# A change to a kernel

A Trainium2 kernel in raw Bass. Each change is traced through the code before it is run; then its result is given, and at the end why.

## The inputs

From the reference program:

~~~python
kernel_name = 'mk_gnn_preln_d1_gnn_r8_ce48a6'
_drawn_inputs = setup_inputs
def setup_inputs(seed: int=0):
    np.random.seed(seed)
    _w = jnp.asarray
    def _rec_inputs():
        import jax
        import jax.numpy as jnp
        _gk = jax.random.key(seed)
        x = -0.000202 + 1 * jax.random.normal(jax.random.fold_in(_gk, 1), (12500, 128), jnp.float32)
        src = jax.random.randint(jax.random.fold_in(_gk, 2), (400000,), 0, 12500, jnp.int32)
        dst = jax.random.randint(jax.random.fold_in(_gk, 3), (400000,), 0, 12500, jnp.int32)
        _o = jnp.argsort(dst, stable=True)
        src = src[_o]
        dst = dst[_o]
        edge_attr_32 = 0.000196303 + 1.00016 * jax.random.normal(jax.random.fold_in(_gk, 11), (400000, 32), jnp.float32)
        return (x, src, dst, edge_attr_32)
    x, src, dst, edge_attr_32 = _rec_inputs()
    def _L0_gnn_setup():
        import jax, jax.numpy as jnp
        import numpy as np
        N, E = (6250, 100000)
        ND, ED, OD = (128, 32, 128)
        key = jax.random.key(seed)
        ks = jax.random.split(key, 12)
        inp = {'x': jax.random.normal(ks[0], (N, ND), dtype=jnp.float32), 'ei': jax.random.randint(ks[1], (2, E), 0, N, dtype=jnp.int64), 'ea': jax.random.normal(ks[2], (E, ED), dtype=jnp.float32), 'w1': jax.random.normal(ks[3], (2 * ND + ED, OD), dtype=jnp.float32) / np.sqrt(2 * ND + ED), 'b1': jnp.zeros((OD,), dtype=jnp.float32), 'w2': jax.random.normal(ks[4], (OD, OD), dtype=jnp.float32) / np.sqrt(OD), 'b2': jnp.zeros((OD,), dtype=jnp.float32), 'w_ih': jax.random.normal(ks[5], (OD, 3 * ND), dtype=jnp.float32) / np.sqrt(OD), 'b_ih': jnp.zeros((3 * ND,), dtype=jnp.float32), 'w_hh': jax.random.normal(ks[6], (ND, 3 * ND), dtype=jnp.float32) / np.sqrt(ND), 'b_hh': jnp.zeros((3 * ND,), dtype=jnp.float32)}
        return inp
    _L0_gnn_all = _L0_gnn_setup()
    _L0_gnn_in = {k: v for k, v in _L0_gnn_all.items() if k in ('w1', 'b1', 'w2', 'b2', 'w_ih', 'b_ih', 'w_hh', 'b_hh')}
    del _L0_gnn_all
    return {'x': x, 'src': src, 'dst': dst, 'edge_attr_32': edge_attr_32, 'L0_gnn_w1': _L0_gnn_in['w1'], 'L0_gnn_b1': _L0_gnn_in['b1'], 'L0_gnn_w2': _L0_gnn_in['w2'], 'L0_gnn_b2': _L0_gnn_in['b2'], 'L0_gnn_w_ih': _L0_gnn_in['w_ih'], 'L0_gnn_b_ih': _L0_gnn_in['b_ih'], 'L0_gnn_w_hh': _L0_gnn_in['w_hh'], 'L0_gnn_b_hh': _L0_gnn_in['b_hh']}
def setup_inputs(seed=0):
    import zlib
    import numpy as np
    out = dict(_drawn_inputs(seed))
    spreads = {'L0_gnn_b1': (0.0, 0.1),
     'L0_gnn_b2': (0.0, 0.1),
     'L0_gnn_b_ih': (0.0, 0.766),
     'L0_gnn_b_hh': (0.0, 0.8)}
    factors = {}
    for name, (base, spread) in spreads.items():
        noise = np.random.default_rng([zlib.crc32(name.encode()), seed]).standard_normal(out[name].shape)
        drawn = base * np.exp(spread * noise) if base else spread * noise
        out[name] = jnp.asarray(drawn.astype(out[name].dtype))
    for name, factor in factors.items():
        out[name] = (out[name] * factor).astype(out[name].dtype)
    return out
~~~

## The kernel

This version passes the check below. Parts that the changes do not touch are left out, as marked.

~~~python
from contextlib import ExitStack
import concourse.bass as bass
from concourse import mybir
ALU = mybir.AluOpType
ACT = mybir.ActivationFunctionType
AX = mybir.AxisListType
F32 = mybir.dt.float32
I32 = mybir.dt.int32
U8 = mybir.dt.uint8
U16 = mybir.dt.uint16
P = 128
EPS = 1e-05
N = 12500
NT = -(-N // P)
NPAD = NT * P
NB = 7
LOADS_AHEAD = 4
N_ZERO_DVE = N // 3
POOL_FROM = 2
ACT_FROM = 6
BATCHES = NT // NB
TAIL = N - (NT - 1) * P
assert BATCHES % 2 == 0 and BATCHES * NB == NT
E = 400000
T = 5
G = 5
GE = T * P
GROUPS = E // GE
CHUNKS = GROUPS // G
TILES = GROUPS * T
assert CHUNKS * G * GE == E
ED = 32
WB = P - ED
W = WB - 1
BMAX = N - W
GW = P // 4
GBMAX = N - GW
GB = 8
FN = N // CHUNKS
assert FN * CHUNKS == N
LAG = 2
LN = LAG * FN
SETS = ((0, 1, 2), (3, 4))
NSETS = len(SETS)
SET_OF = {s: k for k, members in enumerate(SETS) for s in members}
STARTS = {members[0]: k for k, members in enumerate(SETS)}
ENDS = {members[-1]: k for k, members in enumerate(SETS)}
ONEHOT_PLACE = (0, 1, 2, 0, 1)
AHEAD = 3
PGAP = P + 4
PICKED = (2, 3, 4)
NPICKS = len(PICKED) * P
N_ACT = (40, 40, 40, 40, 40)
N_DVE = (40, 32, 40, 32, 40)
PER_TURN = tuple(a + d for a, d in zip(N_ACT, N_DVE))
FIRST = tuple(sum(PER_TURN[:k]) for k in range(G + 1))
ROOM = max(PER_TURN)
ABREAST = 16
assert FIRST[G] == NPICKS and not any(n % 8 for n in N_ACT + N_DVE)
def turns_of(slot):
    return max(k + 1 for k in range(G) if FIRST[k] < (slot + 1) * P)
def slots_in(turn):
    return range(FIRST[turn] // P, (FIRST[turn + 1] - 1) // P + 1)
def parts_of(n):
    return [(k, min(k + ABREAST, n)) for k in range(0, n, ABREAST)]
SCRATCH = 8192
HT_AT = SCRATCH + P
IN_RANGE = "src holds node indices, 0 to N - 1, and they are made into places in a row of hT"
assert HT_AT + 4 * N <= 2 ** 16
BASE_IN_RANGE = "a window's base is a least node index, and a minimum holds it so that the window ends with the nodes"
D = 128
GATES = 3 * D
ROW = D + 4
def sums_of(k):
    return len(SETS[k]) + 1
def gather_tiles(s):
    return T - 1 if s in PICKED else T
def gnn_kernel(nc, x, src_cols, dst_cols, dst_rows, src_tiles, dst_tiles, ea_t, w1, b1, w2, b2, w_ih, b_ih, w_hh, b_hh, out):
    p_rows = nc.dram_tensor("p_rows", [NPAD, D], F32, kind="Internal").ap()
    base_f_dram = nc.dram_tensor("base_f_dram", [CHUNKS, NSETS], F32, kind="Internal").ap()
    part_f_dram = nc.dram_tensor("part_f_dram", [CHUNKS, G], F32, kind="Internal").ap()
    part_i_dram = nc.dram_tensor("part_i_dram", [CHUNKS, GB], U16, kind="Internal").ap()
    base_i_dram = nc.dram_tensor("base_i_dram", [CHUNKS, NSETS], I32, kind="Internal").ap()
    q_rows = nc.dram_tensor("q_rows", [NPAD, D], F32, kind="Internal").ap()
    pick_dram = nc.dram_tensor("pick_dram", [CHUNKS, NPICKS], U16, kind="Internal").ap()
    sum_rows = nc.dram_tensor("sum_rows", [NPAD, ROW], F32, kind="Internal").ap()
    with ExitStack() as ctx:
        def sb(name, shape, dt=F32):
            return ctx.enter_context(nc.sbuf_tensor(name, shape, dt))
        def sem(name):
            return ctx.enter_context(nc.semaphore(name))
        def sems(name, n):
            return [sem(f"{name}{i}") for i in range(n)]
        hT = sb("hT", [P, NPAD])
        acc = sb("acc", [P, NPAD])
        xt = acc[:, :].rearrange("p (n f) -> p n f", f=D)
        low = sb("low", [P, NPAD])
        deg = low[0:1, :]
        SW = NB * D
        stage = [low[:, k * SW:(k + 1) * SW].rearrange("p (n f) -> p n f", f=D) for k in range(2)]
        at = 2 * SW
        dst_nat = low[0:CHUNKS, at:at + G * GE].bitcast(I32)
        at += G * GE
# ... lines 104 to 109 left out
        wih_sb = low[:, at:at + GATES]
        at += GATES
        xn = [low[:, at + k * NB * D:at + (k + 1) * NB * D] for k in range(2)]
        at += 2 * NB * D
        hT_batch = [low[:, at + k * NB * D:at + (k + 1) * NB * D] for k in range(2)]
        at += 2 * NB * D
        base_i = low[ED:ED + 1, at:at + CHUNKS * NSETS].bitcast(I32)
        at += CHUNKS * NSETS
        part_i = low[ED:ED + 1, at:at + CHUNKS * GB // 2].bitcast(U16)
        at += CHUNKS * GB // 2
        assert at <= NPAD
        picks = low[2 * ED:2 * ED + 1, NPAD - G * ROOM // 2:NPAD].bitcast(U16)
        assert at <= NPAD - G * ROOM // 2
        dst_int = sb("dst_int", [P, G * T], I32)
        dst_rel = sb("dst_rel", [P, G * T])
        rows = sb("rows", [P, G, T, D])
        onehot = sb("onehot", [P, 1 + max(ONEHOT_PLACE), T, GW + GB])
        places = onehot[:, :, :, :].rearrange("p g t w -> p (g t w)")[0:CHUNKS, 0:NPICKS].bitcast(I32)
        short_places = onehot[:, :, :, :].rearrange("p g t w -> p (g t w)")[0:CHUNKS, NPICKS:NPICKS + NPICKS // 2].bitcast(U16)
# ... lines 129 to 132 left out
        node_at = sb("node_at", [P, CHUNKS * NSETS])
        iota_p = sb("iota_p", [P, 1])
        rhs = sb("rhs", [P, NSETS, D])
        h_win = sb("h_win", [P, W])
        w1_dst = sb("w1_dst", [P, D])
        w1_keep = sb("w1_keep", [P, D])
        picked = sb("picked", [P, NPICKS])
        picked_bytes, hT_bytes = picked[:, :].bitcast(U8), hT[:, :].bitcast(U8)
        idx = sb("idx", [P, G, T], I32)
        count = sb("count", [WB, G])
        set_count = sb("set_count", [WB, NSETS])
        ident = sb("ident", [P, P])
        iota_w = sb("iota_w", [P, W])
        w2ih = sb("w2ih", [P, GATES])
        whh_sb = sb("whh_sb", [P, GATES])
        b2_col = sb("b2_col", [P, 1])
        b2ih = sb("b2ih", [1, GATES])
# ... lines 150 to 187 left out
        g_zero = rows[:, 4, 1:3, :].rearrange("p t f -> p (t f)")[:, 0:ROW]
        g_b1, g_one = rhs[0:1, 0, :], lhs[0:1, 0, 0, 0:P]
        g_cols = sb("g_cols", [P, 4])
        g_dstf, g_count, g_isdup, g_outf = (g_cols[:, k:k + 1] for k in range(4))
        ps = ctx.enter_context(nc.psum_tensor("ps", [P, 4096], F32))
        pre_ps = [ps[:, 1024 + k * 1024:1024 + k * 1024 + GE] for k in range(2)]
        seg_ps = ps[:, 3072:3072 + G * GW]
        count_ps = ps[0:1, 3072 + G * GW:3072 + G * GW + W]
        g_dst_ps = ps[:, 0:P]
        gate_ps = ps[:, 3584:3584 + 4 * FN].rearrange("p (g n) -> p g n", g=4)
        back_ps = ps[0:FN, 3584:3584 + D]
        gate_ps1 = ps[0:1, 3584:3584 + P]
        q_ps = ps[0:W, 0:D]
        iota_ps = ps[:, 512:512 + W]
# ... lines 202 to 208 left out
        ident_zeroed, consts_ready, ranges_ready, viol_ready, violT_ready, flag_ready = (sem(n) for n in (
            "ident_zeroed", "consts_ready", "ranges_ready", "viol_ready", "violT_ready", "flag_ready"))
# ... lines 211 to 218 left out
        p_ready, p_copied, p_stored = (sems(n, 2) for n in ("p_ready", "p_copied", "p_stored"))
        dst_rel_ready, ones_set, acc_zeroed, deg_zeroed, iota_kept = (sem(n) for n in (
            "dst_rel_ready", "ones_set", "acc_zeroed", "deg_zeroed", "iota_kept"))
        idx_in, ea_in, dst_row_in, rows_in = (sems(n, G) for n in ("idx_in", "ea_in", "dst_row_in", "rows_in"))
        onehot_ready, lhs_ready, pre_ready = (sems(n, G) for n in ("onehot_ready", "lhs_ready", "pre_ready"))
        summed, message_ready, seg_ready = (sems(n, G) for n in ("summed", "message_ready", "seg_ready"))
        h_win_ready, q_ready, rhs_ready, acc_added, counted = (sems(n, NSETS) for n in (
            "h_win_ready", "q_ready", "rhs_ready", "acc_added", "counted"))
        gates_ready, rz_ready, n_pre_ready, cand_ready, upd_ready, back_ready, out_ready, x_fin_in, stored = (sem(n) for n in (
            "gates_ready", "rz_ready", "n_pre_ready", "cand_ready", "upd_ready", "back_ready", "out_ready", "x_fin_in", "stored"))
        fin_chain = sem("fin_chain")
        picked_dve, picked_act = (sem(n) for n in ("picked_dve", "picked_act"))
        pick_in = sems("pick_in", G)
        src_in, places_ready, places_stored = (sem(n) for n in ("src_in", "places_ready", "places_stored"))
# ... lines 233 to 239 left out
        block = ctx.enter_context(nc.Block())
        def wait(eng, s, value):
            if not (isinstance(value, int) and value <= 0):
                eng.wait_ge(s, value)
        def before(c, s, back):
            c2, s2 = (c, s - back) if s >= back else (c - 1, s - back + G)
            return None if isinstance(c, int) and c2 < 0 else (c2, s2)
        def after(c, s, ahead):
            return (c, s + ahead) if s + ahead < G else (c + 1, s + ahead - G)
        def exists(group):
            return group is not None and not (isinstance(group[0], int) and group[0] >= CHUNKS)
        def onehot_holder(c, s):
            return before(c, s, next(b for b in range(1, G + 1) if ONEHOT_PLACE[(s - b) % G] == ONEHOT_PLACE[s]))
        def set_before(c, k):
            c2, k2 = (c, k - 1) if k else (c - 1, NSETS - 1)
            return None if isinstance(c, int) and c2 < 0 else (c2, k2)
        def over_chunks(eng, body, first=0):
            for c in range(first, LAG + 2):
                body(c)
            with eng.Fori(LAG + 2, CHUNKS - 1) as c:
                body(c)
            body(CHUNKS - 1)
        def finishing(c):
            known = isinstance(c, int)
            return (c - LAG if not known or LAG <= c < CHUNKS else None, c - LAG - 1 if not known or c > LAG else None)
        def over_fin(eng, body):
            body(0)
            with eng.Fori(1, CHUNKS) as n:
                body(n)
        def choose(eng, fast, general):
            eng.wait_ge(flag_ready, 1)
            misfit = eng.value_load(flag_i[0:1, 0:1], min_val=0, max_val=1)
            with eng.If(misfit == 0):
                fast()
            with eng.Else():
                general()
        @block.sync
        def _(sp):
            def load_x(k, par):
                xv = x[0:(NT - 1) * P, :].rearrange("(n p) f -> p n f", p=P)
                sp.dma_start(xt[:, bass.ds(k * NB, NB), :], xv[:, bass.ds(k * NB, NB), :]).then_inc(x_in[par], 16)
            pv = p_rows.rearrange("(n p) f -> p n f", p=P)
            def store(i, par):
                sp.wait_ge(p_copied[par], i + 1)
                sp.dma_start(pv[:, bass.ds((i * 2 + par) * NB, NB), :], stage[par]).then_inc(p_stored[par], 16)
            def load_next(i, par):
                sp.wait_ge(x_in[par], i * 16)
                load_x(i * 2 + par, par)
# ... lines 288 to 308 left out
            def load_indices(c, s):
                wait(sp, rows_in[s], c * (16 * gather_tiles(s)))
                sp.dma_start(idx[:, s, :], src_cols[bass.ds(c * (G * P) + s * P, P), :]).then_inc(idx_in[s], 16)
            for s in range(G):
                load_indices(0, s)
            part = G * GE // LOADS_AHEAD
            def load_ranges(k):
                sp.dma_start(dst_nat[:, k * part:(k + 1) * part], dst_rows[:, k * part:(k + 1) * part]).then_inc(dstn_in, 16)
            store(turns + 0, 0)
            load_ranges(0)
            load_ranges(1)
            store(turns + 0, 1)
            sp.dma_start(rhs[WB:P, :, :], w1[2 * D:2 * D + ED, :].unsqueeze(1).to_broadcast([ED, NSETS, D])).then_inc(weights_in, 16)
            sp.dma_start(rhs[W:WB, :, :], b1.unsqueeze(0).unsqueeze(0).to_broadcast([1, NSETS, D])).then_inc(weights_in, 16)
            store(turns + 1, 0)
            load_ranges(2)
# ... lines 325 to 340 left out
            def load_picks(c, s):
                wait(sp, picked_act, (c - 1) * G + s + 1)
                wait(sp, picked_dve, (c - 1) * G + s + 1)
                sp.dma_start(picks[:, s * ROOM:s * ROOM + PER_TURN[s]],
                             pick_dram[bass.ds(c, 1), FIRST[s]:FIRST[s + 1]]).then_inc(pick_in[s], 16)
            def load_destinations(c):
                wait(sp, dst_rel_ready, c)
                sp.dma_start(dst_int[:], dst_cols[:, bass.ds(c * (G * T), G * T)]).then_inc(dst_in, 16)
            def load_group(c, s):
                wait(sp, lhs_ready[s], c)
                sp.dma_start(dst_row[:, s, :], dst_rows[bass.ds(c, 1), s * GE:(s + 1) * GE].to_broadcast([WB, GE])).then_inc(dst_row_in[s], 16)
                wait(sp, pre_ready[s], c)
                sp.dma_start(lhs[WB:P, s, :, 0:P],
                             ea_t[:, bass.ds(c * (G * GE) + s * GE, GE)].rearrange("f (t p) -> f t p", t=T)).then_inc(ea_in[s], 16)
            def chunk(c):
                for s in range(G):
                    ahead = after(c, s, AHEAD)
                    if exists(ahead):
                        if not (isinstance(ahead[0], int) and ahead[0] == 0):
                            load_indices(*ahead)
                        load_group(*ahead)
                        if not (isinstance(ahead[0], int) and ahead[0] == 0):
                            load_picks(*ahead)
                    if s == 2 and exists((c + 1, 0)):
                        load_destinations(c + 1)
            def fast():
# ... lines 367 to 373 left out
                for par in range(2):
                    sp.wait_ge(p_stored[par], BATCHES // 2 * 16)
                    sp.wait_ge(hT_kept[par], BATCHES // 2)
                sp.dma_start(deg[0:1, 0:N], acc[0:1, 0:N]).then_inc(deg_zeroed, 16)
                sp.wait_ge(ranges_ready, 1)
                sp.wait_ge(w2ih_copied, 2)
                over_chunks(sp, chunk)
            def general():
# ... lines 382 to 387 left out
                with sp.Fori(0, TILES) as t:
                    sp.wait_ge(g_scattered, t * 16 + 16)
                    sp.dma_start(g_src, src_tiles[bass.ds(t, 1), :].rearrange("o p -> p o")).then_inc(g_src_in, 16)
                    sp.dma_start(g_dst, dst_tiles[bass.ds(t, 1), :].rearrange("o p -> p o")).then_inc(g_dst_in, 16)
                    sp.dma_start(lhs[WB:P, 0, 0, 0:P], ea_t[:, bass.ds(t * P, P)]).then_inc(g_ea_in, 16)
                sp.wait_ge(g_scattered, TILES * 16 + 16)
                def load_sums(j):
                    wait(sp, g_sumsT_ready, j)
                    sp.dma_start(g_sum, sum_rows[bass.ds(j * P, P), :]).then_inc(g_sums_in, 16)
                load_sums(0)
                with sp.Fori(1, NT) as j:
                    load_sums(j)
            choose(sp, fast, general)
        @block.gpsimd
        def _(pool):
            nc.gpsimd.memset(ident[:], 0.0).then_inc(ident_zeroed, 1)
            nc.gpsimd.memset(xt[:, NT - 1, :], 0.0).then_inc(pad_zeroed, 1)
            nc.gpsimd.memset(zero_col[:], 0.0)
            nc.gpsimd.iota(iota_w[:], [[1, W]], base=0, channel_multiplier=0, allow_small_or_imprecise_dtypes=True)
            nc.gpsimd.iota(iota_p[:], [[1, 1]], base=0, channel_multiplier=1, allow_small_or_imprecise_dtypes=True)
            nc.gpsimd.iota(floor_c[:], [[1, 1]], base=-FN, channel_multiplier=FN, allow_small_or_imprecise_dtypes=True)
            pool.wait_ge(ident_zeroed, 1)
            nc.gpsimd.affine_select(out=ident[:], in_=ident[:], compare_op=ALU.not_equal, fill=1.0, base=0,
                                    pattern=[[-1, P]], channel_multiplier=1).then_inc(consts_ready, 1)
            def normalise(i, par, first):
                pool.wait_ge(shift_ready[par], i + 1)
                if not first:
                    pool.wait_ge(xT_ready[par], i)
                k = ACT_FROM - POOL_FROM
                xr = acc[:, bass.ds((i * 2 + par) * (NB * D) + POOL_FROM * D, k * D)].rearrange("p (n f) -> p n f", f=D)
                y = xn[par][:, POOL_FROM * D:ACT_FROM * D].rearrange("p (n f) -> p n f", f=D)
                scale, offset = (v[:, par, POOL_FROM:ACT_FROM].unsqueeze(2).to_broadcast([P, k, D]) for v in (rstd, shift))
                nc.gpsimd.tensor_tensor(y, xr, scale, ALU.mult).then_inc(scaled[par], 1)
                pool.wait_ge(scaled[par], i + 1)
                nc.gpsimd.tensor_tensor(y, y, offset, ALU.add).then_inc(xn_pool_ready[par], 1)
            for par in range(2):
                normalise(0, par, True)
# ... lines 425 to 427 left out
            for par in range(2):
                pool.wait_ge(p_stored[par], BATCHES // 2 * 16)
            arrived_reg = pool.alloc_register("indices_arrived")
            def chunk(c):
# ... lines 432 to 435 left out
                for s in range(G):
                    pool.wait_ge(p_stored[1], BATCHES // 2 * 16)
                    pool.wait_ge(idx_in[s], arrived)
                    wait(pool, seg_ready[s], c)
                    for t in range(gather_tiles(s)):
                        pool.indirect_dma_start(
# ... lines 442 to 483 left out
            def deviation(i, par):
                act.wait_ge(aggr_done[par], i + 1)
                nc.scalar.activation(std[:, par, :], mv[:, par, :, 1], ACT.Sqrt, bias=eps_col[:]).then_inc(std_ready[par], 1)
            def normalise(i, par, first):
                act.wait_ge(shift_ready[par], i + 1)
                if not first:
                    act.wait_ge(xT_ready[par], i)
                for t in range(ACT_FROM, NB):
                    last = nc.scalar.activation(xn[par][:, t * D:(t + 1) * D],
                                                acc[:, bass.ds((i * 2 + par) * (NB * D) + t * D, D)], ACT.Identity,
                                                bias=shift[:, par, t:t + 1], scale=rstd[:, par, t:t + 1])
                last.then_inc(xn_act_ready[par], 1)
            def relu_tiles(i, par, first):
                act.wait_ge(xT_ready[par], i + 1)
                if not first:
                    act.wait_ge(p_ready[par], i)
                nc.scalar.activation(hT_batch[par], xT_ps[par], ACT.Relu).then_inc(hT_ready[par], 1)
                nc.scalar.activation(hT[:, bass.ds((i * 2 + par) * (NB * D), NB * D)], xT_ps[par], ACT.Relu).then_inc(hT_kept[par], 1)
            def copy_products(i, par, first):
                act.wait_ge(p_ready[par], i + 1)
                if not first:
                    act.wait_ge(p_stored[par], i * 16)
                nc.scalar.copy(stage[par].rearrange("p n f -> p (n f)"), p_ps[par]).then_inc(p_copied[par], 1)
            def turn(i, first):
                deviation(i, 1)
                normalise(i, 0, False)
                relu_tiles(i - 1, 1, first)
                copy_products(i - 1, 0, first)
                deviation(i + 1, 0)
                normalise(i, 1, False)
                relu_tiles(i, 0, False)
                copy_products(i - 1, 1, first)
# ... lines 516 to 556 left out
            def copy_window(c, k):
                b = nc.values_load(base_i[0:1, bass.ds(c * NSETS + k, 1)], (mybir.EngineType.Activation,), min_val=0, max_val=BMAX,
                                   skip_runtime_bounds_check_because=BASE_IN_RANGE)
                old = set_before(c, k)
                if old:
                    act.wait_ge(q_ready[old[1]], old[0] + 1)
                nc.scalar.copy(h_win[:], hT[:, bass.ds(b, W)]).then_inc(h_win_ready[k], 1)
            def copy_q(c, k):
                act.wait_ge(q_ready[k], c + 1)
                wait(act, pre_ready[SETS[k][-1]], c)
                nc.scalar.copy(rhs[0:W, k, :], q_ps).then_inc(rhs_ready[k], 1)
            def wait_picks(c, s):
                act.wait_ge(pick_in[s], c * 16 + 16)
                for slot in slots_in(s):
                    wait(act, pre_ready[PICKED[slot]], c)
            def load_picks(s, part):
                at = s * ROOM
                _, found = nc.values_load_multi_w_load_instructions(
                    picks[0:1, at + part[0]:at + part[1]], (mybir.EngineType.Activation,),
                    min_val=HT_AT, max_val=HT_AT + 4 * (N - 1), skip_runtime_bounds_check_because=IN_RANGE)
                return found
            def pick_columns(s, part, found):
                for k, place in enumerate(found, FIRST[s] + part[0]):
                    last = nc.scalar.copy(picked_bytes[:, 4 * k:4 * k + 4], hT_bytes[:, bass.ds(place - HT_AT, 4)])
                if part[1] == N_ACT[s]:
                    last.then_inc(picked_act, 1)
            def relu_message(c, s):
                act.wait_ge(summed[s], c + 1)
                m = rows[:, s, 0:gather_tiles(s), :]
                nc.scalar.activation(m, m, ACT.Relu).then_inc(message_ready[s], 1)
                if s in PICKED:
                    nc.scalar.activation(rows[:, s, T - 1, :], pre_ps[s % 2][:, (T - 1) * D:GE], ACT.Relu).then_inc(message_ready[s], 1)
            def load_x_fin(n):
                wait(act, out_ready, n)
                act.dma_start(x_fin[:], x[bass.ds(n * FN, FN), :]).then_inc(x_fin_in, 16)
            def gate_activations(n):
                act.wait_ge(gates_ready, n + 1)
                wait(act, upd_ready, n)
                for g in range(2):
                    last = nc.scalar.activation(rz[:, g, :], gate_ps[:, g, :], ACT.Sigmoid, bias=brz_col[:, g:g + 1])
                last.then_inc(rz_ready, 1)
            def candidate(n):
                act.wait_ge(n_pre_ready, n + 1)
                nc.scalar.activation(cand[:], cand[:], ACT.Tanh, bias=bih_col[:, 2:3]).then_inc(cand_ready, 1)
            def store(n):
                act.wait_ge(out_ready, n + 1)
                act.dma_start(out[bass.ds(n * FN, FN), :], out_fin[:]).then_inc(stored, 16)
# ... lines 604 to 626 left out
            def chunk(c):
                for s in range(G):
                    step(c, s)
            def fin(n):
                load_x_fin(n)
                gate_activations(n)
                candidate(n)
                store(n)
            def finish_last():
                n = CHUNKS - LAG
                act.wait_ge(seg_ready[1], CHUNKS)
                act.dma_start(last_x, x[N - LN:N, :].rearrange("(k p) f -> p k f", p=FN)).then_inc(x_fin_in, 16)
                for g in range(2):
                    act.wait_ge(gates_ready, n + 1 + g)
                    nc.scalar.activation(last_rz[:, g, :], last_ps[g], ACT.Sigmoid, bias=brz_col[:, g:g + 1]).then_inc(rz_ready, 1)
                act.wait_ge(n_pre_ready, n + 1)
                nc.scalar.activation(last_cand, last_cand, ACT.Tanh, bias=bih_col[:, 2:3]).then_inc(cand_ready, 1)
                act.wait_ge(out_ready, n + 1)
                act.dma_start(out[N - LN:N, :].rearrange("(k p) f -> p k f", p=FN), last_out).then_inc(stored, 16)
                act.wait_ge(stored, (n + 1) * 16)
            def fast():
                copy_window(0, 0)
                over_chunks(act, chunk)
                relu_message(CHUNKS - 1, G - 2)
                relu_message(CHUNKS - 1, G - 1)
                n = CHUNKS - LAG - 1
                load_x_fin(n)
                gate_activations(n)
                candidate(n)
                store(n)
                finish_last()
# ... lines 658 to 660 left out
                def q_tile(j):
                    wait(act, g_q_ready, j)
                    nc.scalar.copy(g_bc, hT[:, bass.ds(j * P, P)]).then_inc(g_h_ready, 1)
                    wait(act, g_q_stored, j * 16)
                    act.wait_ge(g_q_ready, j + 1)
                    nc.scalar.copy(g_q, seg_ps[:, 0:D]).then_inc(g_q_copied, 1)
# ... lines 667 to 680 left out
        def _(dve):
            chain = [0]
            def link(ins):
                chain[0] += 1
                ins.then_inc(dve_chain, 1)
                dve.wait_ge(dve_chain, chain[0])
# ... lines 687 to 702 left out
            def scales(i, par, first):
                if not first:
                    dve.wait_ge(xn_pool_ready[par], i)
                dve.wait_ge(std_ready[par], i + 1)
                nc.vector.reciprocal(rstd[:, par, :], std[:, par, :]).then_inc(rstd_done[par], 1)
                dve.wait_ge(rstd_done[par], i + 1)
                nc.vector.scalar_tensor_tensor(out=shift[:, par, :], in0=mv[:, par, :, 0], scalar=-1.0, in1=rstd[:, par, :],
                                               op0=ALU.mult, op1=ALU.mult).then_inc(shift_ready[par], 1)
            def normalise(i, par, first):
                if not first:
                    dve.wait_ge(xT_ready[par], i)
                for t in range(POOL_FROM):
                    last = nc.vector.tensor_scalar(xn[par][:, t * D:(t + 1) * D],
                                                   acc[:, bass.ds((i * 2 + par) * (NB * D) + t * D, D)],
                                                   mv[:, par, t, 0:1], rstd[:, par, t:t + 1], ALU.subtract, ALU.mult)
                last.then_inc(xn_dve_ready[par], 1)
# ... lines 719 to 759 left out
            nc.vector.tensor_scalar(viol[0:CHUNKS, 0:1], viol[0:CHUNKS, 0:1], float(GW - 1), None, ALU.subtract)
            dve.wait_ge(consts_ready, 1)
            link(nc.vector.tensor_tensor(viol[0:CHUNKS, 1:2], floor_c[0:CHUNKS, :], viol[0:CHUNKS, 1:2], ALU.subtract))
            nc.vector.tensor_tensor(viol[0:CHUNKS, 2:3], viol[0:CHUNKS, 0:1], viol[0:CHUNKS, 1:2], ALU.max).then_inc(viol_ready, 1)
            dve.wait_ge(src_in, 16)
            nc.vector.tensor_scalar(short_places, places, 4, HT_AT, ALU.mult, ALU.add).then_inc(places_ready, 1)
            for par in range(2):
                dve.wait_ge(xT_ready[par], BATCHES // 2)
            nc.vector.memset(acc[:, 0:N_ZERO_DVE], 0.0).then_inc(acc_zeroed, 1)
            dve.wait_ge(bias_in, 48)
            nc.vector.tensor_tensor(brz_col[:], bih_col[:, 0:2], bhh_col[:, 0:2], ALU.add)
            dve.wait_ge(base_bc_in, 32)
            dve.wait_ge(base_i_in, 32)
            nc.vector.tensor_scalar(node_at[:], base_bc[:], iota_p[:], None, ALU.add).then_inc(ones_set, 1)
            nc.vector.memset(lhs[2 * ED:WB, :, :, 0:P], 1.0).then_inc(ones_set, 1)
            dve.wait_ge(hT_kept[0], BATCHES // 2)
            nc.vector.tensor_copy(iota_ps, iota_w[:]).then_inc(iota_kept, 1)
            dve.wait_ge(ones_set, 2)
            dve.wait_ge(iota_kept, 1)
            def relative(c):
                dve.wait_ge(dst_in, c * 16 + 16)
                wait(dve, onehot_ready[G - 1], c)
                nc.vector.tensor_tensor(dst_rel[:].rearrange("p (g t) -> p g t", g=G), dst_int[:].rearrange("p (g t) -> p g t", g=G),
                                        part_bc[:, bass.ds(c * G, G)].unsqueeze(2).to_broadcast([P, G, T]),
                                        ALU.subtract).then_inc(dst_rel_ready, 1)
            def build_onehot(c, s):
                user = onehot_holder(c, s)
                if user:
                    dve.wait_ge(seg_ready[user[1]], user[0] + 1)
                dve.wait_ge(dst_rel_ready, c + 1)
                nc.vector.tensor_tensor(onehot[:, ONEHOT_PLACE[s], :, 0:GW],
                                        dst_rel[:, s * T:(s + 1) * T].unsqueeze(2).to_broadcast([P, T, GW]),
                                        iota_ps[:, 0:GW].unsqueeze(1).to_broadcast([P, T, GW]), ALU.is_equal).then_inc(onehot_ready[s], 1)
            def build_lhs(c, s):
                dve.wait_ge(dst_row_in[s], c * 16 + 16)
                wait(dve, pre_ready[s], c)
                wait(dve, counted[SET_OF[s]], c)
                nc.vector.tensor_scalar(lhs[0:W, s, :, 0:P], dst_row[0:W, s, :].rearrange("w (t p) -> w t p", t=T),
                                        node_at[0:W, bass.ds(c * NSETS + SET_OF[s], 1)], 0.0, ALU.is_equal, ALU.add,
                                        accum_out=count[0:W, s:s + 1]).then_inc(lhs_ready[s], 1)
            def sum_counts(c, k):
                members = SETS[k]
                for s in members:
                    dve.wait_ge(lhs_ready[s], c + 1)
                wait(dve, seg_ready[members[-1]], c)
                nc.vector.tensor_reduce(set_count[0:W, k:k + 1], count[0:W, members[0]:members[-1] + 1], AX.X, ALU.add).then_inc(counted[k], 1)
            def wait_picks(c, s):
                dve.wait_ge(pick_in[s], c * 16 + 16)
                for slot in slots_in(s):
                    wait(dve, pre_ready[PICKED[slot]], c)
            def load_picks(s, part):
                at = s * ROOM + N_ACT[s]
                _, found = nc.values_load_multi_w_load_instructions(
                    picks[0:1, at + part[0]:at + part[1]], (mybir.EngineType.DVE,),
                    min_val=HT_AT, max_val=HT_AT + 4 * (N - 1), skip_runtime_bounds_check_because=IN_RANGE)
                return found
            def pick_columns(s, part, found):
                for k, place in enumerate(found, FIRST[s] + N_ACT[s] + part[0]):
                    last = nc.vector.tensor_copy(picked_bytes[:, 4 * k:4 * k + 4], hT_bytes[:, bass.ds(place - HT_AT, 4)])
                if part[1] == N_DVE[s]:
                    last.then_inc(picked_dve, 1)
            def add_pre(c, s):
                k = gather_tiles(s)
                dve.wait_ge(pre_ready[s], c + 1)
                dve.wait_ge(rows_in[s], c * (16 * k) + 16 * k)
                r = rows[:, s, 0:k, :].rearrange("p t f -> p (t f)")
                nc.vector.tensor_tensor(r, r, pre_ps[s % 2][:, 0:k * D], ALU.add).then_inc(summed[s], 1)
            def load_bases(c):
                _, parts = nc.values_load_multi_w_load_instructions(
                    part_i[0:1, bass.ds(c * GB, GB)], (mybir.EngineType.DVE,), min_val=0, max_val=GBMAX,
                    skip_runtime_bounds_check_because=BASE_IN_RANGE)
                _, bases = nc.values_load_multi_w_load_instructions(
                    base_i[0:1, bass.ds(c * NSETS, NSETS)], (mybir.EngineType.DVE,), min_val=0, max_val=BMAX,
                    skip_runtime_bounds_check_because=BASE_IN_RANGE)
                return parts, bases
            def add_segments(c, k, found):
                parts, bases = found
                dve.wait_ge(seg_ready[SETS[k][-1]], c + 1)
                old = set_before(c, k)
                if old:
                    dve.wait_ge(acc_added[old[1]], (old[0] + 1) * sums_of(old[1]))
                for at, s in enumerate(SETS[k]):
                    if at:
                        dve.wait_ge(acc_added[k], c * sums_of(k) + at)
                    part = acc[:, bass.ds(parts[s], GW)]
                    nc.vector.tensor_tensor(part, part, seg_ps[:, s * GW:(s + 1) * GW], ALU.add).then_inc(acc_added[k], 1)
                row = deg[0:1, bass.ds(bases[k], W)]
                nc.vector.tensor_tensor(row, row, count_ps, ALU.add).then_inc(acc_added[k], 1)
            def candidate_pre(n):
                dve.wait_ge(rz_ready, n + 1)
                nc.vector.scalar_tensor_tensor(out=upd[:], in0=gate_ps[:, 3, :], scalar=bhh_col[:, 2:3], in1=rz[:, 0, :],
                                               op0=ALU.add, op1=ALU.mult).then_inc(fin_chain, 1)
                dve.wait_ge(fin_chain, n * 3 + 1)
                nc.vector.tensor_tensor(cand[:], upd[:], gate_ps[:, 2, :], ALU.add).then_inc(n_pre_ready, 1)
            def update(n):
                dve.wait_ge(cand_ready, n + 1)
                h = hT[:, bass.ds(n * FN, FN)]
                nc.vector.tensor_tensor(upd[:], h, cand[:], ALU.subtract).then_inc(fin_chain, 1)
                dve.wait_ge(fin_chain, n * 3 + 2)
                nc.vector.tensor_tensor(upd[:], upd[:], rz[:, 1, :], ALU.mult).then_inc(fin_chain, 1)
                dve.wait_ge(fin_chain, n * 3 + 3)
                nc.vector.tensor_tensor(upd[:], upd[:], cand[:], ALU.add).then_inc(upd_ready, 1)
            def residual(n):
                dve.wait_ge(back_ready, n + 1)
                dve.wait_ge(x_fin_in, n * 16 + 16)
                wait(dve, stored, n * 16)
                nc.vector.tensor_tensor(out_fin[:], x_fin[:], back_ps, ALU.add).then_inc(out_ready, 1)
            def step(c, s, bases):
                n, ending = finishing(c)
# ... lines 869 to 874 left out
                parts, found = parts_of(N_DVE[s]), []
                wait_picks(c, s)
                if s == 1 and old:
                    add_pre(*old)
                    found.append(load_picks(s, parts[0]))
                build_lhs(c, s)
                if s in ENDS:
                    sum_counts(c, ENDS[s])
                found.append(load_picks(s, parts[len(found)]))
                if s != 1 and old:
                    add_pre(*old)
                    found.append(load_picks(s, parts[1]))
                if old:
                    build_onehot(*old)
# ... lines 889 to 900 left out
            def chunk(c):
                bases = None
                for s in range(G):
                    step(c, s, bases)
                    if s == 0 and not (isinstance(c, int) and c == 0):
                        bases = load_bases(c - 1)
            def fin(n):
                candidate_pre(n)
                update(n)
                residual(n)
            def finish_last():
                n = CHUNKS - LAG
                dve.wait_ge(rz_ready, n + 1)
                nc.vector.scalar_tensor_tensor(out=last_upd, in0=last_ps[3], scalar=bhh_col[:, 2:3], in1=last_rz[:, 0, :],
                                               op0=ALU.add, op1=ALU.mult).then_inc(fin_chain, 1)
                dve.wait_ge(fin_chain, n * 3 + 1)
                nc.vector.tensor_tensor(last_cand, last_upd, last_ps[2], ALU.add).then_inc(n_pre_ready, 1)
# ... lines 918 to 950 left out
                    def then(ins):
                        step[0] += 1
                        ins.then_inc(g_chain, 1)
                        dve.wait_ge(g_chain, t * steps + step[0])
# ... lines 955 to 980 left out
        def _(pe):
            pe.wait_ge(consts_ready, 1)
            pe.wait_ge(w1_in, 16)
            def transpose_rows(i, par, first):
                pe.wait_ge(xn_dve_ready[par], i + 1)
                pe.wait_ge(xn_pool_ready[par], i + 1)
                pe.wait_ge(xn_act_ready[par], i + 1)
                if not first:
                    pe.wait_ge(hT_kept[par], i)
                for t in range(NB):
                    last = nc.tensor.transpose(xT_ps[par][:, t * D:(t + 1) * D], xn[par][:, t * D:(t + 1) * D], ident[:])
                last.then_inc(xT_ready[par], 1)
            def products(i, par, first):
                pe.wait_ge(hT_ready[par], i + 1)
                if not first:
                    pe.wait_ge(p_copied[par], i)
                for t in range(NB):
                    last = nc.tensor.matmul(p_ps[par][:, t * D:(t + 1) * D], hT_batch[par][:, t * D:(t + 1) * D], w1_src,
                                            start=True, stop=True)
                last.then_inc(p_ready[par], 1)
# ... lines 1001 to 1027 left out
            def window_product(c, k):
                old = set_before(c, k)
                if old:
                    pe.wait_ge(rhs_ready[old[1]], old[0] + 1)
                pe.wait_ge(h_win_ready[k], c + 1)
                nc.tensor.matmul(q_ps, h_win[:], w1_dst[:], start=True, stop=True).then_inc(q_ready[k], 1)
            def pre_activation(c, s):
                old = before(c, s, {0: 1, 1: 3}.get(s, 2))
# ... lines 1036 to 1038 left out
                pe.wait_ge(rhs_ready[k], c + 1)
                pe.wait_ge(lhs_ready[s], c + 1)
                pe.wait_ge(ea_in[s], c * 16 + 16)
                for t in range(T):
# ... lines 1043 to 1054 left out
            def segment_sums(c, s):
                k = SET_OF[s]
                pe.wait_ge(onehot_ready[s], c + 1)
                pe.wait_ge(message_ready[s], c * 2 + 2 if s in PICKED else c + 1)
                old = set_before(c, k)
                if s in STARTS and old:
                    pe.wait_ge(acc_added[old[1]], (old[0] + 1) * sums_of(old[1]))
                for t in range(T):
                    done = nc.tensor.matmul(seg_ps[:, s * GW:(s + 1) * GW], rows[:, s, t, :], onehot[:, ONEHOT_PLACE[s], t, 0:GW],
                                            start=(t == 0), stop=(t == T - 1))
                if s in ENDS:
                    pe.wait_ge(counted[k], c + 1)
                    done = nc.tensor.transpose(count_ps, set_count[0:W, k:k + 1], ident[0:W, 0:W])
                done.then_inc(seg_ready[s], 1)
            def gates(n):
                if not (isinstance(n, int) and n == 0):
                    wait(pe, out_ready, n)
                a, d, h = (v[:, bass.ds(n * FN, FN)] for v in (acc, deg, hT))
                for g in range(3):
                    cols = slice(g * D, (g + 1) * D)
                    nc.tensor.matmul(gate_ps[:, g, :], w2ih[:, cols], a, start=True, stop=False)
                    last = nc.tensor.matmul(gate_ps[:, g, :], b2ih[0:1, cols], d, start=False, stop=(g == 2))
                    if g < 2:
                        nc.tensor.matmul(gate_ps[:, g, :], whh_sb[:, cols], h, start=False, stop=True)
                nc.tensor.matmul(gate_ps[:, 3, :], whh_sb[:, 2 * D:3 * D], h, start=True, stop=True).then_inc(gates_ready, 1)
            def back(n):
                pe.wait_ge(upd_ready, n + 1)
                nc.tensor.transpose(back_ps, upd[:], ident[:]).then_inc(back_ready, 1)
            def step(c, s):
                n, ending = finishing(c)
# ... lines 1085 to 1096 left out
                if s == 4 and n is not None:
                    pe.wait_ge(acc_added[NSETS - 1], c * sums_of(NSETS - 1))
                    gates(n)
            def chunk(c):
                for s in range(G):
                    step(c, s)
            def fin(n):
                gates(n)
                back(n)
# ... lines 1106 to 1139 left out
                def q_tile(j):
                    pe.wait_ge(g_h_ready, j + 1)
                    wait(pe, g_q_copied, j)
                    nc.tensor.matmul(seg_ps[:, 0:D], g_bc, w1_dst[:], start=True, stop=False)
                    nc.tensor.matmul(seg_ps[:, 0:D], g_one, g_b1, start=False, stop=True).then_inc(g_q_ready, 1)
# ... lines 1145 to 1155 left out
                def transpose_sums(j):
                    pe.wait_ge(g_sums_in, j * 16 + 16)
                    wait(pe, g_sumsT_kept, j)
                    nc.tensor.transpose(seg_ps[:, 0:P], g_sum[:, 0:D], ident[:])
                    nc.tensor.transpose(gate_ps1, g_sum[:, D:D + 1], ident[:]).then_inc(g_sumsT_ready, 1)
# ... lines 1161 to 1166 left out
_OUTS = [((N, D), "float32")]
def kernel(**inputs):
# ... lines 1169 to 1189 left out
    for name, a in laid.items():
        arrays[f"in_{name}_dram"] = a
        args.append(nc.dram_tensor(f"in_{name}_dram", a.shape, _mybir.dt.from_np(a.dtype), kind="ExternalInput").ap())
    for i, (shape, dtype) in enumerate(_OUTS):
        dt = _mybir.dt.from_np(_np.dtype(dtype))
        args.append(nc.dram_tensor(f"out_{i}_dram", shape, dt, kind="ExternalOutput").ap())
# ... lines 1196 to 1199 left out
~~~

## The check

Each version is built for the chip and then run in the instruction-level simulator with its race detector on. The run must end, and the outputs must be finite and agree with the reference within bounds. A version can fail by a data race, a semaphore race, a deadlock, NaN or inf, wrong values, a read of memory that it has not written, or a refusal by the build. The simulator fills memory that was never written with NaN and refuses most reads of bytes that still belong to an earlier tile. The race detector takes semaphore waits and drains, with what follows from them, as order. Queue order serves between TensorE's matmuls and transposes, except in the row-tile case below; on another engine it does not order a compute instruction's write after an earlier compute instruction's read, whatever the distance. It also counts as data races, when nothing orders them, two engines on one PSUM bank and 32-partition quadrant, reads included; two matmuls from different row tiles of one tiling mode into one bank and quadrant; and two Pool instructions in which different Q7 cores both read or both write the same 16 partitions, the cores being counted from each operand's start partition. A wait on an engine's compute instruction covers its earlier compute instructions. Most reads of SBUF or PSUM bytes last written under another tensor's name are refused, padding included.

## Change 1, to the kernel above

~~~diff
--- before.py
+++ after.py
@@ -72,7 +72,7 @@
 GATES = 3 * D
 ROW = D + 4
 def sums_of(k):
-    return len(SETS[k]) + 1
+    return len(SETS[k])
 def gather_tiles(s):
     return T - 1 if s in PICKED else T
 def gnn_kernel(nc, x, src_cols, dst_cols, dst_rows, src_tiles, dst_tiles, ea_t, w1, b1, w2, b2, w_ih, b_ih, w_hh, b_hh, out):
@@ -92,9 +92,9 @@
         def sems(name, n):
             return [sem(f"{name}{i}") for i in range(n)]
         hT = sb("hT", [P, NPAD])
-        acc = sb("acc", [P, NPAD])
+        sums = sb("sums", [P, 2, NPAD])
+        acc, low = sums[:, 0, :], sums[:, 1, :]
         xt = acc[:, :].rearrange("p (n f) -> p n f", f=D)
-        low = sb("low", [P, NPAD])
         deg = low[0:1, :]
         SW = NB * D
         stage = [low[:, k * SW:(k + 1) * SW].rearrange("p (n f) -> p n f", f=D) for k in range(2)]
@@ -113,13 +113,10 @@
         at += 2 * NB * D
         hT_batch = [low[:, at + k * NB * D:at + (k + 1) * NB * D] for k in range(2)]
         at += 2 * NB * D
-        base_i = low[ED:ED + 1, at:at + CHUNKS * NSETS].bitcast(I32)
-        at += CHUNKS * NSETS
-        part_i = low[ED:ED + 1, at:at + CHUNKS * GB // 2].bitcast(U16)
-        at += CHUNKS * GB // 2
         assert at <= NPAD
-        picks = low[2 * ED:2 * ED + 1, NPAD - G * ROOM // 2:NPAD].bitcast(U16)
-        assert at <= NPAD - G * ROOM // 2
+        base_i = sb("base_i", [1, CHUNKS * NSETS], I32)[:, :]
+        part_i = sb("part_i", [1, CHUNKS * GB], U16)[:, :]
+        picks = sb("picks", [1, G * ROOM], U16)[:, :]
         dst_int = sb("dst_int", [P, G * T], I32)
         dst_rel = sb("dst_rel", [P, G * T])
         rows = sb("rows", [P, G, T, D])
@@ -139,8 +136,7 @@
         picked = sb("picked", [P, NPICKS])
         picked_bytes, hT_bytes = picked[:, :].bitcast(U8), hT[:, :].bitcast(U8)
         idx = sb("idx", [P, G, T], I32)
-        count = sb("count", [WB, G])
-        set_count = sb("set_count", [WB, NSETS])
+        ones_col = sb("ones_col", [P, 1])
         ident = sb("ident", [P, P])
         iota_w = sb("iota_w", [P, W])
         w2ih = sb("w2ih", [P, GATES])
@@ -191,8 +187,8 @@
         g_dstf, g_count, g_isdup, g_outf = (g_cols[:, k:k + 1] for k in range(4))
         ps = ctx.enter_context(nc.psum_tensor("ps", [P, 4096], F32))
         pre_ps = [ps[:, 1024 + k * 1024:1024 + k * 1024 + GE] for k in range(2)]
-        seg_ps = ps[:, 3072:3072 + G * GW]
-        count_ps = ps[0:1, 3072 + G * GW:3072 + G * GW + W]
+        seg_ps = ps[:, 3072:3072 + G * 2 * GW]
+        group_ps = seg_ps.rearrange("p (g k n) -> p g k n", g=G, k=2)
         g_dst_ps = ps[:, 0:P]
         gate_ps = ps[:, 3584:3584 + 4 * FN].rearrange("p (g n) -> p g n", g=4)
         back_ps = ps[0:FN, 3584:3584 + D]
@@ -222,8 +218,8 @@
         idx_in, ea_in, dst_row_in, rows_in = (sems(n, G) for n in ("idx_in", "ea_in", "dst_row_in", "rows_in"))
         onehot_ready, lhs_ready, pre_ready = (sems(n, G) for n in ("onehot_ready", "lhs_ready", "pre_ready"))
         summed, message_ready, seg_ready = (sems(n, G) for n in ("summed", "message_ready", "seg_ready"))
-        h_win_ready, q_ready, rhs_ready, acc_added, counted = (sems(n, NSETS) for n in (
-            "h_win_ready", "q_ready", "rhs_ready", "acc_added", "counted"))
+        h_win_ready, q_ready, rhs_ready, acc_added = (sems(n, NSETS) for n in (
+            "h_win_ready", "q_ready", "rhs_ready", "acc_added"))
         gates_ready, rz_ready, n_pre_ready, cand_ready, upd_ready, back_ready, out_ready, x_fin_in, stored = (sem(n) for n in (
             "gates_ready", "rz_ready", "n_pre_ready", "cand_ready", "upd_ready", "back_ready", "out_ready", "x_fin_in", "stored"))
         fin_chain = sem("fin_chain")
@@ -403,6 +399,7 @@
             nc.gpsimd.memset(ident[:], 0.0).then_inc(ident_zeroed, 1)
             nc.gpsimd.memset(xt[:, NT - 1, :], 0.0).then_inc(pad_zeroed, 1)
             nc.gpsimd.memset(zero_col[:], 0.0)
+            nc.gpsimd.memset(ones_col[:], 1.0)
             nc.gpsimd.iota(iota_w[:], [[1, W]], base=0, channel_multiplier=0, allow_small_or_imprecise_dtypes=True)
             nc.gpsimd.iota(iota_p[:], [[1, 1]], base=0, channel_multiplier=1, allow_small_or_imprecise_dtypes=True)
             nc.gpsimd.iota(floor_c[:], [[1, 1]], base=-FN, channel_multiplier=FN, allow_small_or_imprecise_dtypes=True)
@@ -772,10 +769,12 @@
             dve.wait_ge(base_i_in, 32)
             nc.vector.tensor_scalar(node_at[:], base_bc[:], iota_p[:], None, ALU.add).then_inc(ones_set, 1)
             nc.vector.memset(lhs[2 * ED:WB, :, :, 0:P], 1.0).then_inc(ones_set, 1)
+            dve.wait_ge(p_copied[1], BATCHES // 2)
+            nc.vector.memset(seg_ps, 0.0).then_inc(iota_kept, 1)
             dve.wait_ge(hT_kept[0], BATCHES // 2)
             nc.vector.tensor_copy(iota_ps, iota_w[:]).then_inc(iota_kept, 1)
             dve.wait_ge(ones_set, 2)
-            dve.wait_ge(iota_kept, 1)
+            dve.wait_ge(iota_kept, 2)
             def relative(c):
                 dve.wait_ge(dst_in, c * 16 + 16)
                 wait(dve, onehot_ready[G - 1], c)
@@ -793,16 +792,8 @@
             def build_lhs(c, s):
                 dve.wait_ge(dst_row_in[s], c * 16 + 16)
                 wait(dve, pre_ready[s], c)
-                wait(dve, counted[SET_OF[s]], c)
                 nc.vector.tensor_scalar(lhs[0:W, s, :, 0:P], dst_row[0:W, s, :].rearrange("w (t p) -> w t p", t=T),
-                                        node_at[0:W, bass.ds(c * NSETS + SET_OF[s], 1)], 0.0, ALU.is_equal, ALU.add,
-                                        accum_out=count[0:W, s:s + 1]).then_inc(lhs_ready[s], 1)
-            def sum_counts(c, k):
-                members = SETS[k]
-                for s in members:
-                    dve.wait_ge(lhs_ready[s], c + 1)
-                wait(dve, seg_ready[members[-1]], c)
-                nc.vector.tensor_reduce(set_count[0:W, k:k + 1], count[0:W, members[0]:members[-1] + 1], AX.X, ALU.add).then_inc(counted[k], 1)
+                                        node_at[0:W, bass.ds(c * NSETS + SET_OF[s], 1)], None, ALU.is_equal).then_inc(lhs_ready[s], 1)
             def wait_picks(c, s):
                 dve.wait_ge(pick_in[s], c * 16 + 16)
                 for slot in slots_in(s):
@@ -828,12 +819,8 @@
                 _, parts = nc.values_load_multi_w_load_instructions(
                     part_i[0:1, bass.ds(c * GB, GB)], (mybir.EngineType.DVE,), min_val=0, max_val=GBMAX,
                     skip_runtime_bounds_check_because=BASE_IN_RANGE)
-                _, bases = nc.values_load_multi_w_load_instructions(
-                    base_i[0:1, bass.ds(c * NSETS, NSETS)], (mybir.EngineType.DVE,), min_val=0, max_val=BMAX,
-                    skip_runtime_bounds_check_because=BASE_IN_RANGE)
-                return parts, bases
-            def add_segments(c, k, found):
-                parts, bases = found
+                return parts
+            def add_segments(c, k, parts):
                 dve.wait_ge(seg_ready[SETS[k][-1]], c + 1)
                 old = set_before(c, k)
                 if old:
@@ -841,10 +828,8 @@
                 for at, s in enumerate(SETS[k]):
                     if at:
                         dve.wait_ge(acc_added[k], c * sums_of(k) + at)
-                    part = acc[:, bass.ds(parts[s], GW)]
-                    nc.vector.tensor_tensor(part, part, seg_ps[:, s * GW:(s + 1) * GW], ALU.add).then_inc(acc_added[k], 1)
-                row = deg[0:1, bass.ds(bases[k], W)]
-                nc.vector.tensor_tensor(row, row, count_ps, ALU.add).then_inc(acc_added[k], 1)
+                    part = sums[:, :, bass.ds(parts[s], GW)]
+                    nc.vector.tensor_tensor(part, part, group_ps[:, s, :, :], ALU.add).then_inc(acc_added[k], 1)
             def candidate_pre(n):
                 dve.wait_ge(rz_ready, n + 1)
                 nc.vector.scalar_tensor_tensor(out=upd[:], in0=gate_ps[:, 3, :], scalar=bhh_col[:, 2:3], in1=rz[:, 0, :],
@@ -878,8 +863,6 @@
                     add_pre(*old)
                     found.append(load_picks(s, parts[0]))
                 build_lhs(c, s)
-                if s in ENDS:
-                    sum_counts(c, ENDS[s])
                 found.append(load_picks(s, parts[len(found)]))
                 if s != 1 and old:
                     add_pre(*old)
@@ -1060,11 +1043,11 @@
                 if s in STARTS and old:
                     pe.wait_ge(acc_added[old[1]], (old[0] + 1) * sums_of(old[1]))
                 for t in range(T):
-                    done = nc.tensor.matmul(seg_ps[:, s * GW:(s + 1) * GW], rows[:, s, t, :], onehot[:, ONEHOT_PLACE[s], t, 0:GW],
+                    nc.tensor.matmul(group_ps[:, s, 0, :], rows[:, s, t, :], onehot[:, ONEHOT_PLACE[s], t, 0:GW],
+                                     start=(t == 0), stop=(t == T - 1))
+                for t in range(T):
+                    done = nc.tensor.matmul(group_ps[0:1, s, 1, :], ones_col[:], onehot[:, ONEHOT_PLACE[s], t, 0:GW],
                                             start=(t == 0), stop=(t == T - 1))
-                if s in ENDS:
-                    pe.wait_ge(counted[k], c + 1)
-                    done = nc.tensor.transpose(count_ps, set_count[0:W, k:k + 1], ident[0:W, 0:W])
                 done.then_inc(seg_ready[s], 1)
             def gates(n):
                 if not (isinstance(n, int) and n == 0):
~~~

### Trace

1. The diff, in order.
- `sums_of(k)`: 4 and 3 become 3 and 2, which alters the `acc_added` thresholds.
- `acc` and `low` become the two planes of one `sums` [128, 2, NPAD]. `deg` remains partition 0 of `low`.
- `base_i`, `part_i` and `picks` leave `low` for own one-partition tensors.
- `count` and `set_count` go; `ones_col` [128, 1] arrives.
- `seg_ps` grows to 5 * 64 = 320 columns, viewed as `group_ps` [p, g, 2, 32]; `count_ps` goes.
- The `counted` semaphores go.
- Pool fills `ones_col`.
- DVE zeroes `seg_ps` after `p_copied[1]`; `iota_kept` is now waited at 2.
- `build_lhs` loses its accumulator output; `sum_counts` goes.
- `load_bases` returns only `parts`; `add_segments` adds both planes at once.
- `segment_sums` makes counts by five more matmuls; the transpose goes.

2. Semaphore arithmetic. `add_segments` increments `acc_added[k]` once per member: chunk 0 leaves 3 for set 0 and 2 for set 1. Inside a set, `acc_added[k], c * sums_of(k) + at` gives 1 and 2 at c = 0; at c = 60 set 0 waits for 181 and 182; at c = 124, 373 and 374. PE waits `(old[0] + 1) * sums_of(old[1])`, and before `gates` `c * sums_of(NSETS - 1)` = 2c, which means the adds of chunk c - 1 are in. The thresholds agree with the increments. The printed waits on `counted` are the one in `build_lhs` and the one in `segment_sums`, and both go with it.

3. PSUM room. `seg_ps` covers columns 3072 to 3391. Bank 6 ends at 3583, so each output stays within one bank, and `gate_ps` starts at 3584 in bank 7. Does a count matmul disturb the sums of its group? Its first has `start=True`, which the Trainium skill's PSUM page says clears the written bits of the whole bank on the quadrants written, not the data. The five message matmuls of group s are complete in issue order by then, and no further matmul accumulates onto them. The next group starts its own columns. The bits cause no wrong sum.

4. Count operands. `ones_col[:]` is [128, 1] stationary, the onehot slice is [128, 32] moving, and the output is [1, 32] at partition 0. Shapes agree, and the K extent is 128 as in the message matmuls. `ones_col` is written by Pool before the affine select that increments `consts_ready`; PE begins with `pe.wait_ge(consts_ready, 1)`, and a wait on an engine's compute instruction covers its earlier compute instructions. Order is present.

5. Partitions 1 to 127 of the count halves. DVE will read them in every add, yet matmuls write only partition 0. The writer is `nc.vector.memset(seg_ps, 0.0)`. At M = 1 the data of the inactive partitions stays, so they remain zero. Before it, `p_copied[1]` at 7 = BATCHES // 2 covers ACT's final read of `p_ps[1]`; the place of `p_ps` is in left-out lines. PE's first `segment_sums` waits `onehot_ready`, which DVE gives after `iota_kept` reached 2. ACT's count reaches 7 as SP's stores already require. No cycle is visible in the printed lines.

6. Legality of the new add. `part = sums[:, :, bass.ds(parts[s], GW)]` is [128, 2, 32] with plane step NPAD = 12544, and `group_ps[:, s, :, :]` is [128, 2, 32]. One tensor input comes from PSUM, one from SBUF, and the partition comes from dim 0. The operand is legal. It does, however, read and rewrite plane 1 on all 128 partitions, where the old row add touched only `deg[0:1, ...]`.

7. Does that collide with former users of `low`? `stage` is read by SP's stores; Pool waits `p_stored` on both parities before its gathers, and DVE's `add_pre` waits `rows_in`, so they are done. `xn` and `hT_batch` are read by PE before its chunks; `seg_ready` covers them. `dst_nat` ends with DVE's violation work. No unordered pair appears from the printed lines. The moved `base_i`, `part_i` and `picks` are safe from overwriting precisely because they left `low`.

8. Who wrote plane 1 on partitions 1 to 127, at the columns the add reads? The parts run from 0 to GBMAX = 12468, so all columns 0 to 12499 can be read.
- Columns 0 to 1791 are the two `stage` buffers: `copy_products` writes all 128 partitions. Chunk 0, with parts near node 0, reads written bytes.
- Columns 1792 to 4991 are `dst_nat = low[0:CHUNKS, ...]`. CHUNKS = 400000 / 640 / 5 = 125, so the DMA from `dst_rows` fills partitions 0 to 124 only. Partitions 125, 126 and 127 have no printed writer.
- The end of `low`: the old code asserts `at <= NPAD - G * ROOM // 2` = 12544 - 200 = 12344. From there up only `picks` lived, on partition 64, and it has now left. Columns 12344 to 12499 have no printed writer on partitions 1 to 127.

9. Could a zeroing cover them? `sp.dma_start(deg[0:1, 0:N], acc[0:1, 0:N])` writes partition 0 alone. `memset(acc[:, 0:N_ZERO_DVE], 0.0)` is plane 0, columns 0 to 4165. The diff adds no write to plane 1; its only new memsets are `ones_col` and `seg_ps`. The rest of the zeroing of `acc` and the views at lines 104 to 109 are left out, but the passing kernel had no printed use for `low` as a zeroed block on all partitions. The suspicion stands.

10. By hand: destinations are sorted, about 100 nodes per chunk, so c = 0 reads columns near 0, and around c = 18 the parts pass 1792. The add then reads `sums[125:128, 1, 1792...]`, never written and filled with NaN. By c = 124 the last parts reach columns near 12499, unwritten on 127 partitions. These lanes never feed `deg[0:1]`, so output values would remain right, but the read occurs in the run itself.

11. Remaining places. `build_lhs` with a single `is_equal` keeps its `pre_ready` and `dst_row_in` waits. The removed PSUM reads of `count_ps` leave no waiter. Growth is 1000 + 2000 + 800 bytes plus padding, and the total cannot be formed.

12. Weighing: semaphores, PSUM and matmul shapes hold. The fault is that the widened add reads plane 1 on partitions nobody initialised, on every schedule once the parts pass column 1792. It should show as a read of never-written memory. Only an unseen initialisation of `low` would save it.

Verdict before the run: it reads memory that it has not written, or goes out of bounds (chance of passing: 13 in 100).

### Result

The version read memory that it had not written, or went out of bounds.

~~~text
RuntimeError: Attempt to read data for sbuf tensor sums (id: 7) accessed memory that's partially uninitialized
~~~

## Trying a fix

Steps 8 to 10 found it: the message's `sums` is partially uninitialized because its plane 1 lacks writes on partitions 125 to 127 and near column 12344 upward. The old DMA zeroes only `deg[0:1, 0:N]`. It must cover every partition that the widened add reads.

~~~diff
--- before.py
+++ after.py
@@ -371,5 +371,5 @@
                     sp.wait_ge(p_stored[par], BATCHES // 2 * 16)
                     sp.wait_ge(hT_kept[par], BATCHES // 2)
-                sp.dma_start(deg[0:1, 0:N], acc[0:1, 0:N]).then_inc(deg_zeroed, 16)
+                sp.dma_start(low[:, 0:N], acc[:, 0:N]).then_inc(deg_zeroed, 16)
                 sp.wait_ge(ranges_ready, 1)
                 sp.wait_ge(w2ih_copied, 2)
~~~

The DMA copies zeros over columns 0 to 12499 of plane 1 on all 128 partitions, and the parts end at 12500. Its increment stays 16. Full-height users of `low` had to be ordered on partition 0 already. The risk is a left-out view on other partitions that is still in use, a left-out zeroing of `acc` that is not full height, or a hidden collision of `memset(seg_ps, 0.0)`. Passing is likelier than not. Chance of passing: 70 in 100.

The patched version passed the check.

The run confirms that plane 1 is initialised wherever the adds read, and bears out the left-out zeroing and waits that the forecast guessed at; it was not run on a chip. The message names only `sums`, neither the plane nor the columns; that one wider write to plane 1 makes the version pass places the fault there. The patch cures the fault and gives up nothing of the change: the widened add stays. As far as printed, nothing but the adds reads the zeros on partitions 1 to 127, so they meet the check's rule and change no output. "near column 12344 upward" starts too high: without the 250 + 500 columns of `base_i` and `part_i`, the tail starts at 11594 or lower. "It must cover" is too strong: an ordered earlier write would also serve.

## Why change 1 failed

The rule is the check's: most reads of memory that was never written fail, the add's among them, even where the result is not used. Before the change the adds touched `low` only at `deg[0:1, ...]`, and the DMA had zeroed that row over columns 0 to 12499. For the adds, the other partitions needed no writer.

Destinations are sorted, about 100 nodes per chunk, so early windows read the written `stage` columns. The likely first refusal is a window that reaches column 1792, near chunk 17.

On a chip the stale lanes would be harmless as far as printed: the Trainium skill's VectorE page calls the partition lanes independent, and `gates` reads only `deg`, partition 0. `finish_last` is partly left out.

The trace in hindsight. The verdict before the run was right. Step 8 decided it: partitions 125 to 127 of columns 1792 to 4991, and the columns above the views, lack a writer.

Step 9 says "The diff adds no write to plane 1"; the new `tensor_tensor(part, part, ...)` does write it, as step 6 says, but only after reading it. What holds is that no initialising write was added.

The failing run settles the doubt in steps 9 and 12 about an unseen initialisation: none covers everything read. Step 8's column 12344 is only an upper bound from the old assertion, and without the two views that left it the bound is 11594; where the tail really begins depends on left-out lines. The patched version's pass also bears out steps 2 to 6: the thresholds, the count matmuls and the operand of the new add held in the run.

To carry over. When an operand is widened from one partition to all 128 over a buffer of reused views, list for each column range which partitions some earlier instruction wrote, even where the extra lanes' results are never used.
